# PE step order and PSUM accumulators of the CIN phase: two alternating banks shared by both CIN layers and the output terms

A Trainium2 kernel in raw Bass, reviewed for correctness before it was run.

## The reference

~~~python
import numpy as np
import jax
import jax.numpy as jnp
def _softmax(x, axis=-1):
    return jax.nn.softmax(x, axis=axis)
def _gelu(x):
    return jax.nn.gelu(x, approximate=True)
def _silu(x):
    return jax.nn.silu(x)
def _sigmoid(x):
    return jax.nn.sigmoid(x)
def _layernorm(x, axis=-1, eps=1e-05):
    m = jnp.mean(x, axis=axis, keepdims=True)
    v = jnp.var(x, axis=axis, keepdims=True)
    return (x - m) / jnp.sqrt(v + eps)
def _scatter_add(tgt, idx, src, axis=0):
    return tgt.at[idx].add(src)
def _segment_sum(src, seg, n):
    return jax.ops.segment_sum(src, seg, n)
kernel_name = 'mk_rec_standalone_d1_rec_r8_aa93ec'
def setup_inputs(seed: int=0):
    np.random.seed(seed)
    _w = jnp.asarray
    def _rec_inputs():
        import jax
        import jax.numpy as jnp
        _rk = jax.random.key(seed)
        r_dense = -0.000171701 + 0.999137 * jax.random.normal(jax.random.fold_in(_rk, 1), (2048, 13), jnp.float32)
        r_sparse = jnp.stack([jax.random.randint(jax.random.fold_in(jax.random.fold_in(_rk, 2), 0), (2048,), 0, 9998, jnp.int32), jax.random.randint(jax.random.fold_in(jax.random.fold_in(_rk, 2), 1), (2048,), 2, 1250, jnp.int32), jax.random.randint(jax.random.fold_in(jax.random.fold_in(_rk, 2), 2), (2048,), 9, 9998, jnp.int32), jax.random.randint(jax.random.fold_in(jax.random.fold_in(_rk, 2), 3), (2048,), 2, 9995, jnp.int32), jax.random.randint(jax.random.fold_in(jax.random.fold_in(_rk, 2), 4), (2048,), 1, 9995, jnp.int32), jax.random.randint(jax.random.fold_in(jax.random.fold_in(_rk, 2), 5), (2048,), 1, 1250, jnp.int32), jax.random.randint(jax.random.fold_in(jax.random.fold_in(_rk, 2), 6), (2048,), 0, 9999, jnp.int32), jax.random.randint(jax.random.fold_in(jax.random.fold_in(_rk, 2), 7), (2048,), 0, 1250, jnp.int32), jax.random.randint(jax.random.fold_in(jax.random.fold_in(_rk, 2), 8), (2048,), 5, 9997, jnp.int32), jax.random.randint(jax.random.fold_in(jax.random.fold_in(_rk, 2), 9), (2048,), 1, 9999, jnp.int32), jax.random.randint(jax.random.fold_in(jax.random.fold_in(_rk, 2), 10), (2048,), 1, 9995, jnp.int32), jax.random.randint(jax.random.fold_in(jax.random.fold_in(_rk, 2), 11), (2048,), 2, 9997, jnp.int32), jax.random.randint(jax.random.fold_in(jax.random.fold_in(_rk, 2), 12), (2048,), 1, 9999, jnp.int32), jax.random.randint(jax.random.fold_in(jax.random.fold_in(_rk, 2), 13), (2048,), 2, 9995, jnp.int32), jax.random.randint(jax.random.fold_in(jax.random.fold_in(_rk, 2), 14), (2048,), 6, 1250, jnp.int32), jax.random.randint(jax.random.fold_in(jax.random.fold_in(_rk, 2), 15), (2048,), 0, 1250, jnp.int32), jax.random.randint(jax.random.fold_in(jax.random.fold_in(_rk, 2), 16), (2048,), 1, 9997, jnp.int32), jax.random.randint(jax.random.fold_in(jax.random.fold_in(_rk, 2), 17), (2048,), 2, 9996, jnp.int32), jax.random.randint(jax.random.fold_in(jax.random.fold_in(_rk, 2), 18), (2048,), 4, 1250, jnp.int32), jax.random.randint(jax.random.fold_in(jax.random.fold_in(_rk, 2), 19), (2048,), 3, 9993, jnp.int32), jax.random.randint(jax.random.fold_in(jax.random.fold_in(_rk, 2), 20), (2048,), 2, 9993, jnp.int32), jax.random.randint(jax.random.fold_in(jax.random.fold_in(_rk, 2), 21), (2048,), 2, 1250, jnp.int32), jax.random.randint(jax.random.fold_in(jax.random.fold_in(_rk, 2), 22), (2048,), 6, 1250, jnp.int32), jax.random.randint(jax.random.fold_in(jax.random.fold_in(_rk, 2), 23), (2048,), 0, 9999, jnp.int32), jax.random.randint(jax.random.fold_in(jax.random.fold_in(_rk, 2), 24), (2048,), 4, 9999, jnp.int32), jax.random.randint(jax.random.fold_in(jax.random.fold_in(_rk, 2), 25), (2048,), 0, 9999, jnp.int32)], axis=1)
        return (r_dense, r_sparse)
    r_dense, r_sparse = _rec_inputs()
    def _L0_rec_setup():
        import jax, jax.numpy as jnp
        import numpy as np
        B, M, V, E, ND = (512, 26, 1250, 32, 13)
        CIN_LAYERS = (128, 128)
        DEEP = (1024, 512, 256)
        DEEP_IN = M * E + ND
        CIN_CORES = sum((h - h // 2 for h in CIN_LAYERS))
        def _xdeepfm(sparse, dense, tables, lin_sparse_w, lin_dense_w, conv1_w, conv1_b, conv2_w, conv2_b, cin_w, cin_b, W1, b1, W2, b2, W3, b3, deep_w, deep_b, bias):
            feat_idx = jnp.arange(M)
            emb = tables[feat_idx, sparse]
            linear_out = lin_sparse_w[feat_idx, sparse].sum(-1) + dense @ lin_dense_w
            x0 = emb
            xk = emb
            res = []
            for w, bb in ((conv1_w, conv1_b), (conv2_w, conv2_b)):
                h = xk.shape[1]
                hp = jnp.einsum('bhd,bmd->bhmd', xk, x0).reshape(-1, h * M, E)
                xn = jax.nn.sigmoid(jnp.einsum('oi,bid->bod', w, hp) + bb[None, :, None])
                half = xn.shape[1] // 2
                xk = xn[:, :half]
                res.append(xn[:, half:])
            cin_feat = jnp.concatenate(res, axis=1).sum(-1)
            cin_out = (cin_feat @ cin_w + cin_b)[:, 0]
            deep_x = jnp.concatenate([emb.reshape(-1, M * E), dense], axis=-1)
            h1 = jnp.tanh(deep_x @ W1 + b1)
            h2 = jnp.tanh(h1 @ W2 + b2)
            h3 = jnp.tanh(h2 @ W3 + b3)
            deep_out = (h3 @ deep_w + deep_b)[:, 0]
            return linear_out + cin_out + deep_out + bias[0]
        key = jax.random.key(seed)
        ks = jax.random.split(key, 20)
        def n(k, shp, s=0.05):
            return jax.random.normal(k, shp, dtype=jnp.float32) * s
        inp = {}
        inp['sparse'] = jax.random.randint(ks[0], (B, M), 0, V)
        inp['dense'] = jax.random.normal(ks[1], (B, ND), dtype=jnp.float32)
        inp['tables'] = n(ks[2], (M, V, E))
        inp['lin_sparse_w'] = n(ks[3], (M, V))
        inp['lin_dense_w'] = n(ks[4], (ND,))
        inp['conv1_w'] = n(ks[5], (CIN_LAYERS[0], M * M))
        inp['conv1_b'] = jnp.zeros((CIN_LAYERS[0],), jnp.float32)
        inp['conv2_w'] = n(ks[6], (CIN_LAYERS[1], CIN_LAYERS[0] // 2 * M))
        inp['conv2_b'] = jnp.zeros((CIN_LAYERS[1],), jnp.float32)
        inp['cin_w'] = n(ks[7], (CIN_CORES, 1))
        inp['cin_b'] = jnp.zeros((1,), jnp.float32)
        dims = [DEEP_IN] + list(DEEP)
        inp['W1'] = n(ks[8], (dims[0], dims[1]))
        inp['b1'] = jnp.zeros((dims[1],), jnp.float32)
        inp['W2'] = n(ks[9], (dims[1], dims[2]))
        inp['b2'] = jnp.zeros((dims[2],), jnp.float32)
        inp['W3'] = n(ks[10], (dims[2], dims[3]))
        inp['b3'] = jnp.zeros((dims[3],), jnp.float32)
        inp['deep_w'] = n(ks[11], (dims[3], 1))
        inp['deep_b'] = jnp.zeros((1,), jnp.float32)
        inp['bias'] = jnp.zeros((1,), jnp.float32)
        return inp
    _L0_rec_all = _L0_rec_setup()
    _L0_rec_in = {k: v for k, v in _L0_rec_all.items() if k in ('tables', 'lin_sparse_w', 'lin_dense_w', 'conv1_w', 'conv1_b', 'conv2_w', 'conv2_b', 'cin_w', 'cin_b', 'W1', 'b1', 'W2', 'b2', 'W3', 'b3', 'deep_w', 'deep_b', 'bias')}
    del _L0_rec_all
    return {'r_dense': r_dense, 'r_sparse': r_sparse, 'L0_rec_tables': _L0_rec_in['tables'], 'L0_rec_lin_sparse_w': _L0_rec_in['lin_sparse_w'], 'L0_rec_lin_dense_w': _L0_rec_in['lin_dense_w'], 'L0_rec_conv1_w': _L0_rec_in['conv1_w'], 'L0_rec_conv1_b': _L0_rec_in['conv1_b'], 'L0_rec_conv2_w': _L0_rec_in['conv2_w'], 'L0_rec_conv2_b': _L0_rec_in['conv2_b'], 'L0_rec_cin_w': _L0_rec_in['cin_w'], 'L0_rec_cin_b': _L0_rec_in['cin_b'], 'L0_rec_W1': _L0_rec_in['W1'], 'L0_rec_b1': _L0_rec_in['b1'], 'L0_rec_W2': _L0_rec_in['W2'], 'L0_rec_b2': _L0_rec_in['b2'], 'L0_rec_W3': _L0_rec_in['W3'], 'L0_rec_b3': _L0_rec_in['b3'], 'L0_rec_deep_w': _L0_rec_in['deep_w'], 'L0_rec_deep_b': _L0_rec_in['deep_b'], 'L0_rec_bias': _L0_rec_in['bias']}
def reference(r_dense, r_sparse, L0_rec_tables, L0_rec_lin_sparse_w, L0_rec_lin_dense_w, L0_rec_conv1_w, L0_rec_conv1_b, L0_rec_conv2_w, L0_rec_conv2_b, L0_rec_cin_w, L0_rec_cin_b, L0_rec_W1, L0_rec_b1, L0_rec_W2, L0_rec_b2, L0_rec_W3, L0_rec_b3, L0_rec_deep_w, L0_rec_deep_b, L0_rec_bias):
    import jax
    import jax.numpy as jnp
    def _L0_rec_ref(sparse, dense, tables, lin_sparse_w, lin_dense_w, conv1_w, conv1_b, conv2_w, conv2_b, cin_w, cin_b, W1, b1, W2, b2, W3, b3, deep_w, deep_b, bias):
        import jax, jax.numpy as jnp
        import numpy as np
        B, M, V, E, ND = (512, 26, 1250, 32, 13)
        CIN_LAYERS = (128, 128)
        DEEP = (1024, 512, 256)
        DEEP_IN = M * E + ND
        CIN_CORES = sum((h - h // 2 for h in CIN_LAYERS))
        def _xdeepfm(sparse, dense, tables, lin_sparse_w, lin_dense_w, conv1_w, conv1_b, conv2_w, conv2_b, cin_w, cin_b, W1, b1, W2, b2, W3, b3, deep_w, deep_b, bias):
            feat_idx = jnp.arange(M)
            emb = tables[feat_idx, sparse]
            linear_out = lin_sparse_w[feat_idx, sparse].sum(-1) + dense @ lin_dense_w
            x0 = emb
            xk = emb
            res = []
            for w, bb in ((conv1_w, conv1_b), (conv2_w, conv2_b)):
                h = xk.shape[1]
                hp = jnp.einsum('bhd,bmd->bhmd', xk, x0).reshape(-1, h * M, E)
                xn = jax.nn.sigmoid(jnp.einsum('oi,bid->bod', w, hp) + bb[None, :, None])
                half = xn.shape[1] // 2
                xk = xn[:, :half]
                res.append(xn[:, half:])
            cin_feat = jnp.concatenate(res, axis=1).sum(-1)
            cin_out = (cin_feat @ cin_w + cin_b)[:, 0]
            deep_x = jnp.concatenate([emb.reshape(-1, M * E), dense], axis=-1)
            h1 = jnp.tanh(deep_x @ W1 + b1)
            h2 = jnp.tanh(h1 @ W2 + b2)
            h3 = jnp.tanh(h2 @ W3 + b3)
            deep_out = (h3 @ deep_w + deep_b)[:, 0]
            return linear_out + cin_out + deep_out + bias[0]
        return _xdeepfm(sparse, dense, tables, lin_sparse_w, lin_dense_w, conv1_w, conv1_b, conv2_w, conv2_b, cin_w, cin_b, W1, b1, W2, b2, W3, b3, deep_w, deep_b, bias)
    y = _L0_rec_ref(r_sparse, r_dense, L0_rec_tables, L0_rec_lin_sparse_w, L0_rec_lin_dense_w, L0_rec_conv1_w, L0_rec_conv1_b, L0_rec_conv2_w, L0_rec_conv2_b, L0_rec_cin_w, L0_rec_cin_b, L0_rec_W1, L0_rec_b1, L0_rec_W2, L0_rec_b2, L0_rec_W3, L0_rec_b3, L0_rec_deep_w, L0_rec_deep_b, L0_rec_bias)
    return y
_drawn_inputs = setup_inputs
def setup_inputs(seed=0):
    import zlib
    import numpy as np
    out = dict(_drawn_inputs(seed))
    spreads = {'L0_rec_conv1_b': (0.0, 0.408),
     'L0_rec_conv2_b': (0.0, 0.344),
     'L0_rec_b1': (0.0, 0.8),
     'L0_rec_b2': (0.0, 0.8),
     'L0_rec_b3': (0.0, 0.8)}
    factors = {'r_dense': 3.433,
     'L0_rec_tables': 8.0,
     'L0_rec_lin_sparse_w': 4.042,
     'L0_rec_lin_dense_w': 4.359,
     'L0_rec_conv1_w': 8.0,
     'L0_rec_conv2_w': 8.0,
     'L0_rec_W1': 2.692,
     'L0_rec_W3': 3.826,
     'L0_rec_deep_w': 2.855}
    for name, (base, spread) in spreads.items():
        noise = np.random.default_rng([zlib.crc32(name.encode()), seed]).standard_normal(out[name].shape)
        drawn = base * np.exp(spread * noise) if base else spread * noise
        out[name] = jnp.asarray(drawn.astype(out[name].dtype))
    for name, factor in factors.items():
        out[name] = (out[name] * factor).astype(out[name].dtype)
    return out
~~~

## The kernel before

This version passed the check below.

Parts that the change does not touch are left out, as marked.

~~~python
from contextlib import ExitStack
import numpy as np
import concourse.bass as bass
from concourse import mybir
F32 = mybir.dt.float32
F32R = mybir.dt.float32r
I32 = mybir.dt.int32
ALU = mybir.AluOpType
ACT = mybir.ActivationFunctionType
AX_X = mybir.AxisListType.X
P = 128
B, M, V, D, ND = 2048, 26, 1250, 32, 13
ROW = D + 1
TILES = B // P
STEP_D = 8
STEPS = D // STEP_D
Q = STEP_D // 2
COLS = STEP_D * P
CHUNK = 512
H = 64
PAIRS = M // 2
K1 = 3
NU = PAIRS + K1
F1N, F2N, F3N = 1024, 512, 256
KD = 7
DEEP_ROWS = M * ROW + ND
LAST_E = M * ROW - (KD - 1) * P
LAST_K = LAST_E + ND
X_LOADS = 2 * (KD + 1)
X_LOADED_AT = range(F1N // P, F1N // P + 4)
GROUPS = B // CHUNK
QUARTER = P // 4
PAIR_ROWS = ((1, slice(QUARTER, 3 * QUARTER)), (0, slice(0, QUARTER)), (0, slice(3 * QUARTER, P)))
def second_of_pair(p):
    return int(QUARTER <= p < 3 * QUARTER)
ACCS = [(0, m) for m in range(F1N // P)] + [(1, m) for m in range(F2N // P)] + [(2, m) for m in range(F3N // P)]
LAYER_ROWS = (KD, F1N // P, F2N // P)
HIDDEN = (F1N + F2N) // P
assert len(ACCS) % 2 == 0
PER_GROUP = 16
ORDER = [0, 1, 2, 3, 8, 4, 5, 6, 9, 7, 10, 11, 12]
BY_PE = (3, 4, 9, 10)
assert sorted(ORDER) == list(range(PAIRS))
COPIED = ((0,), (1, 2), (5, 6), (7, 8), (11, 12))
BY_DMA = tuple(n for ns in COPIED for n in ns)
assert sorted(BY_PE + BY_DMA) == list(range(PAIRS))
STEP_WORK = (
    ("fill", (("K", 0), ("K", 1), ("K", 2))),
    ("of_last", (8, 9, 10)),
    ("fill", (("D", 0), ("D", 1))),
    ("of_last", (11, 12)),
    ("first", 0),
    ("fill", (3, 4)),
    ("of_this", (0, 1, 2)),
    ("first", 1),
    ("fill", (9, 10)),
    ("of_this", (3, 4, 5, 6, 7)),
)
LEFT = tuple(n for kind, what in STEP_WORK if kind == "of_last" for n in what)
DEEP_PARTS = range(0, 3), range(3, KD - 1), range(KD - 1, KD)
TURNS = (0,), (1, 2)
SLOTS = 3
PRO_FILLS = 6
DUMPS = 2
HALF_DUMPS = 3
DEEP_STEP = 1
def step_fills(sl, ahead):
    fills = [use for kind, what in STEP_WORK if kind == "fill" for use in what]
    if ahead == 0 and sl == STEPS - 1:
        fills = [use for use in fills if not is_k(use)]
    if ahead == 0 or sl != DEEP_STEP:
        fills = [use for use in fills if not is_d(use)]
    return fills
def is_k(use):
    return isinstance(use, tuple) and use[0] == "K"
def is_d(use):
    return isinstance(use, tuple) and use[0] == "D"
def is_product(use):
    return isinstance(use, int)
def group_of(n):
    return int(2 * ORDER[n] >= PER_GROUP)
assert all(group_of(n) != group_of(n + 1) for n in BY_PE if n + 1 in BY_PE)
def fill_at(sl, use, ahead):
    return sum(len(step_fills(i, ahead)) for i in range(sl)) + step_fills(sl, ahead).index(use)
def before(place, ahead):
    past = [(-1, use) for use in step_fills(STEPS - 1, 1)]
    here = [(sl, use) for sl in range(STEPS) for use in step_fills(sl, ahead)]
    return (past + here)[len(past) + place - SLOTS]
TILE_FILLS = sum(len(step_fills(sl, 1)) for sl in range(STEPS))
assert TILE_FILLS % SLOTS == 0 and PRO_FILLS % SLOTS == 0
AHEAD = 5, 12, 19
assert AHEAD[-1] <= M
ROW_LOADS = 4
FIRST_FIELDS = range(0, 12), range(12, 24), range(24, M)
# ... lines 95 to 103 left out
def build(nc, table, sparse, dense_t, lin_dense, pair_a, pair_b, diag_ab, w2rows, conv1_b, conv2_b,
          cin_w, scalars, W1, b1, W2, b2, W3, b3, deep_w, select, ident_f, out):
    with ExitStack() as ctx:
        def sb(name, shape, dt=F32):
            return ctx.enter_context(nc.sbuf_tensor(name, shape, dt))
        def pb(name, shape, dt=F32):
            return ctx.enter_context(nc.psum_tensor(name, shape, dt))
        def sem(name):
            return ctx.enter_context(nc.semaphore(name))
# ... lines 113 to 134 left out
        IDX_N = TILES * M
# ... lines 136 to 143 left out
        def sc(name, shape, dt=F32):
            return cin.enter_context(nc.sbuf_tensor(name, shape, dt))
# ... lines 146 to 150 left out
        sel = sc("sel", [P, NU, P], F32R)
        w1s = sc("w1s", [P, K1, P])
        w2s = sc("w2s", [P, PAIRS, H])
        sq = [sc(f"sq{k}", [P, COLS]) for k in range(K1)]
        hp = [sc(f"hp{i}", [P, COLS]) for i in range(len(BY_PE))]
        xb_all = sc("xb", [P, len(BY_DMA) * COLS])
# ... lines 157 to 160 left out
        dense_lo = [xb[7 + i][0:ND, :].bitcast(F32R) for i in range(2)]
        x0t = [sc(f"x0t{i}", [P, CHUNK], F32R) for i in range(STEPS)]
        xk = [sc(f"xk{i}", [P, COLS]) for i in range(2)]
        r1 = sc("r1", [P, STEPS + 1, CHUNK])
        r2 = sc("r2", [P, STEPS + 1, CHUNK])
        cin.close()
        w_hi.append(sb("w_hi1", [P, F1N // P, P], F32R))
        w_lo.append(sb("w_lo1", [P, F1N // P, P], F32R))
        h_raw = [sb(f"h_raw{i}", [P, CHUNK]) for i in range(2)]
        h_hi = sb("h_hi", [P, HIDDEN, CHUNK], F32R)
        h_lo = sb("h_lo", [P, HIDDEN, CHUNK], F32R)
        h3 = sb("h3", [P, F3N // P, B])
        bc = [pb(f"bc{i}", [P, COLS]) for i in range(SLOTS)]
        xn = pb("xn", [P, CHUNK])
        y2 = pb("y2", [P, CHUNK])
        x0_rows = nc.dram_tensor("x0_rows", (TILES, M * ROW, P), F32, kind="Internal").ap()
        dense_halves = nc.dram_tensor("dense_halves", (2, ND, B), F32, kind="Internal").ap()
        x0_halves = nc.dram_tensor("x0_halves", (TILES, 2, M * ROW, P), F32, kind="Internal").ap()
        idx_loaded = [sem(f"idx_loaded{i}") for i in range(2)]
        ident_loaded = sem("ident_loaded")
        sel_loaded = sem("sel_loaded")
        w1_loaded = sem("w1_loaded")
        w2_loaded = sem("w2_loaded")
        deep_loaded = sem("deep_loaded")
        end_loaded = sem("end_loaded")
        w_loaded = [sem(f"w_loaded{i}") for i in range(2)]
        iota_done = sem("iota_done")
# ... lines 188 to 197 left out
        gathered = sem("gathered")
        lin_done = sem("lin_done")
        x0_loaded = [sem(f"x0_loaded{i}") for i in range(2)]
        deep_rounded = sem("deep_rounded")
# ... lines 202 to 228 left out
        out_ready = sem("out_ready")
        row_ready = sem("row_ready")
        stored = sem("stored")
        ALL_STEPS = TILES * STEPS
        def filled_by(t, sl, use, ahead):
            return t * TILE_FILLS + (PRO_FILLS + fill_at(sl, use, ahead) + 1)
        def slot_of(sl, use, ahead):
            return fill_at(sl, use, ahead) % SLOTS
        def squared_by(s, k):
            return s * K1 + (K1 + k + 1)
        def multiplied_by(s, n):
            return s * PAIRS + (n + 1)
        def contracted_by(s, n):
            return s * PAIRS + (n + 1)
        def k_contracted_by(s, c):
            return s * 2 + (2 + c + 1)
        def product(n):
            return hp[BY_PE.index(n)] if n in BY_PE else xb[BY_DMA.index(n)]
        GATHERED = 16 * M
        DEEP_N = len(DEEP_PARTS)
        FOLDS = 2
        SUMS = STEPS - 1 + FOLDS
        def over_tiles(eng, tile):
            tile(0, True, 2)
            with eng.Fori(1, TILES - 2) as t:
                tile(t, False, 2)
            tile(TILES - 2, False, 1)
            tile(TILES - 1, False, 0)
        N_ACC = len(ACCS)
        def over_groups(eng, group):
            group(0, True, False)
            with eng.Fori(1, GROUPS - 1) as g:
                group(g, False, False)
            group(GROUPS - 1, False, True)
        def rows_of(ks):
            return slice(0, LAST_E if ks[-1] == KD - 1 else P)
        def x_tile(k):
            return slice(0, LAST_K if k == KD - 1 else P)
        def weights_by(g, a):
            return g * (16 * N_ACC // 2) + 16 * (a // 2 + 1)
        block = ctx.enter_context(nc.Block())
        IDENT_LOADED, SEL_LOADED, W1_LOADED, W2_LOADED, DEEP_LOADED, END_LOADED = 16, 32, 64, 48, 64, 112
        FIRST_HALVES, FIRST_ROWS = 80, 48
        def load_rows(eng, t, sl, c):
            first = sl * STEP_D + c * Q
            for half in range(2):
                rows = x0_halves[bass.ds(t, 1), half, :, :].rearrange("t (m e) b -> (t m) e b", e=ROW)
                start = H * c + half
                eng.dma_start(x0t[sl][start:start + 2 * M:2, :].bitcast(F32),
                              rows[:, first:first + Q, :].rearrange("m d b -> m (d b)")).then_inc(x0_loaded[sl % 2], 16)
        W1_STEPS = 6
        @block.sync
        def _(sp):
            idx = sparse.rearrange("(t p) m -> p t m", p=P)
            for i, ts in enumerate((slice(0, 1), slice(1, TILES))):
                sp.dma_start(raw_idx[:, ts, :], idx[:, ts, :]).then_inc(idx_loaded[i], 16)
            sp.dma_start(idf[:, :], ident_f).then_inc(ident_loaded, 16)
            for i in range(2):
                half = slice(i * NU // 2, (i + 1) * NU // 2)
                sp.dma_start(hp[i][:, :].rearrange("p (u o) -> p u o", o=P), select[:, half, :]).then_inc(sel_loaded, 16)
            for dst, src in ((bias1[:, :], conv1_b.rearrange("(p o) -> p o", o=1)), (w1a, pair_a), (w1b, pair_b),
                             (diag_w, diag_ab)):
                sp.dma_start(dst, src).then_inc(w1_loaded, 16)
            sp.dma_start(w2s[:, :, :], w2rows).then_inc(w2_loaded, 16)
            for c in range(2):
                sp.dma_start(bias2[H * c:H * c + H, :], conv2_b[H:2 * H].rearrange("(p o) -> p o", o=1)).then_inc(w2_loaded, 16)
            for dst, src in ((dense_rows[:, :], dense_t),
                             (bd1[:, :], b1), (bd2[:, :], b2), (bd3[:, :], b3)):
                sp.dma_start(dst, src).then_inc(deep_loaded, 16)
            for dst, src in ((wdo[:, :], deep_w),
                             (cw1[0:H, :], cin_w[0:H, :]), (cw1[H:P, :], cin_w[0:H, :]),
# ... lines 300 to 302 left out
                             (sc3[:, :], scalars)):
                sp.dma_start(dst, src).then_inc(end_loaded, 16)
            def load_weights(a):
                layer, m = ACCS[a]
# ... lines 307 to 310 left out
            for i in range(2):
                cols = slice(i * COLS, (i + 1) * COLS)
                sp.dma_start(dense_halves[0, :, cols], dense_hi[i].bitcast(F32)).then_inc(dense_dumped, 16)
                sp.dma_start(dense_halves[1, :, cols], dense_lo[i].bitcast(F32)).then_inc(dense_dumped, 16)
            def hold():
                sp.sem_inc(sp_held, 1)
# ... lines 317 to 348 left out
            def load_x(g, part, parts):
# ... lines 350 to 357 left out
                for dst, src in loads[part * X_LOADS // parts:(part + 1) * X_LOADS // parts]:
                    sp.dma_start(dst, src).then_inc(x_loaded, 16)
            def spread_by_dma(t, sl, i):
                ns = COPIED[i]
                at = BY_DMA.index(ns[0])
                fields = x0_rows[bass.ds(t, 1), :, :].rearrange("t (m e) b -> t m e b", e=ROW)
                for f, parts in PAIR_ROWS:
# ... lines 365 to 367 left out
                    dst = xb_all[parts, at * COLS:(at + len(ns)) * COLS].rearrange("p (m c) -> p m c", c=COLS)
                    sp.dma_start(dst, rows).then_inc(spread[i], 16)
            def tile(t, is_first, ahead):
                for sl in range(STEPS):
# ... lines 372 to 409 left out
            over_groups(sp, deep_group)
            sp.wait_ge(row_ready, 1)
            sp.dma_start(out.rearrange("(g n) -> g n", n=CHUNK),
                         orow[0:32 * (GROUPS - 1) + 1:32, :]).then_inc(stored, 16)
            sp.wait_ge(stored, 16)
        @block.gpsimd
        def _(pool):
            nc.gpsimd.iota(field_base, [[0, TILES], [V, M]], base=0, channel_multiplier=0).then_inc(iota_done, 1)
            for x in x0t:
                nc.gpsimd.memset(x[:, :].bitcast(F32), 0.0).then_inc(pads_cleared, 1)
# ... lines 420 to 431 left out
            def add_up(t, sl, r, step, read, each, out_sum):
# ... lines 433 to 435 left out
                if sl > 1:
                    pool.wait_ge(step, t * SUMS + (sl - 1))
                nc.gpsimd.tensor_tensor(total, r[:, 0, :] if sl == 1 else total, r[:, sl, :], ALU.add).then_inc(step, 1)
                if sl == STEPS - 1:
                    pool.wait_ge(step, t * SUMS + (STEPS - 1))
# ... lines 441 to 448 left out
            def free_emb(t, dense_turned):
                pool.wait_ge(filled, dense_turned)
                pool.wait_ge(lin_done, t + 1)
                stage(t + 1)
            def tile(t, is_first, ahead):
# ... lines 454 to 482 left out
        def _(dve):
# ... lines 484 to 502 left out
            nc.vector.tensor_reduce(diag, diag_w.rearrange("p (o m) -> p o m", o=P), AX_X, ALU.add).then_inc(w1_step, 1)
            nc.vector.tensor_tensor(w1s[:, :, :], w1a, w1b, ALU.add).then_inc(w1_step, 1)
            dve.wait_ge(w1_step, 2)
            nc.vector.tensor_scalar(w1s[:, :, :], w1s[:, :, :], 0.5, None, ALU.mult).then_inc(w1_step, 1)
            dve.wait_ge(w1_step, 3)
            nc.vector.tensor_scalar(diag, diag, -0.5, None, ALU.mult).then_inc(w1_step, 1)
            dve.wait_ge(w1_step, 4)
            nc.vector.tensor_scalar(w1s[0:M, 0, :], w1s[0:M, 0, :], 4.0, None, ALU.mult).then_inc(w1_step, 1)
            dve.wait_ge(w1_step, 5)
            nc.vector.tensor_tensor(w1s[0:M, 0, :], w1s[0:M, 0, :], diag, ALU.add).then_inc(w1_step, 1)
            dve.wait_ge(end_loaded, END_LOADED)
            nc.vector.tensor_reduce(bias_out[:, :], sc3[:, :], AX_X, ALU.add).then_inc(bias_summed, 1)
            def sum_linear(t):
                nc.vector.tensor_reduce(lin_sum[:, bass.ds(t, 1)], emb[:, 0:M, D], AX_X, ALU.add).then_inc(lin_done, 1)
            def lower_deep(ks):
                rows, ks = rows_of(ks), slice(ks[0], ks[-1] + 1)
                nc.vector.tensor_tensor(deep_halves[rows, 1, ks, :], deep_t[rows, ks, :],
                                        deep_halves[rows, 0, ks, :], ALU.subtract).then_inc(deep_lowered, 1)
            def lower_w(g, a):
                dve.wait_ge(w_high, g * N_ACC + (a + 1))
# ... lines 523 to 558 left out
            over_tiles(dve, tile)
            dve.wait_ge(r1_step, TILES * SUMS)
            dve.wait_ge(r2_step, TILES * SUMS)
            def deep_group(g, is_first, is_last):
                for a in range(N_ACC):
                    if not (is_last and a == N_ACC - 1):
                        lower_w(g, a + 1)
                    if a < HIDDEN:
                        dve.wait_ge(h_high, g * HIDDEN + (a + 1))
                        nc.vector.tensor_tensor(h_lo[:, a, :], h_raw[a % 2][:, :], h_hi[:, a, :], ALU.subtract).then_inc(h_low, 1)
            over_groups(dve, deep_group)
        @block.tensor
        def _(pe):
            def turn_deep(slot, ks):
                rows = emb[:, :, :].rearrange("p m e -> p (m e)")
                for at, k in enumerate(ks):
                    n = min(P, M * ROW - k * P)
                    last = nc.tensor.transpose(bc[slot][0:n, at * P:(at + 1) * P], rows[:, k * P:k * P + n], idf[:, :])
                last.then_inc(filled, 1)
            def spread_pair(n, slot, x):
                for c in range(2):
                    first = H * c + (H // 2) * group_of(n)
                    rows = slice(first, first + H // 2)
                    last = nc.tensor.matmul(bc[slot][:, c * CHUNK:(c + 1) * CHUNK], sel[rows, ORDER[n], :], x[rows, :],
                                            start=True, stop=True)
                last.then_inc(filled, 1)
            def spread_sum(k, slot, x):
                for c in range(2):
                    rows = slice(H * c, H * c + H)
                    last = nc.tensor.matmul(bc[slot][:, c * CHUNK:(c + 1) * CHUNK], sel[rows, PAIRS + k, :], x[rows, :],
                                            start=True, stop=True)
                last.then_inc(filled, 1)
            def contract_k(c):
                cols = slice(c * CHUNK, (c + 1) * CHUNK)
                for k in range(K1):
                    last = nc.tensor.matmul(xn[:, :], w1s[:, k, :], sq[k][:, cols], start=(k == 0), stop=(k == K1 - 1))
                last.then_inc(k_contracted, 1)
            def contract(n):
                src = product(n)
                for c in range(2):
                    last = nc.tensor.matmul(y2[H * c:H * c + H, :], w2s[:, ORDER[n], :], src[:, c * CHUNK:(c + 1) * CHUNK],
                                            start=(n == 0), stop=(n == PAIRS - 1))
                last.then_inc(contracted, 1)
            def slot_free(t, sl, use, is_first, ahead):
                place = fill_at(sl, use, ahead)
                if is_first and place < SLOTS:
                    pe.wait_ge(squared, place + 1)
                    return
                at, held = before(place, ahead)
                s = t * STEPS + at
                if is_product(held):
                    pe.wait_ge(multiplied, multiplied_by(s, held))
                elif is_k(held):
                    pe.wait_ge(squared, squared_by(s, held[1]))
                else:
                    pe.wait_ge(deep_rounded, t * DEEP_N + (DEEP_N + TURNS[held[1]][-1] + 1))
            def fill(t, sl, use, ahead):
                slot = slot_of(sl, use, ahead)
                s = t * STEPS + sl
                if is_product(use):
                    spread_pair(use, slot, x0t[sl])
                elif is_k(use):
                    if use[1] == 0:
                        pe.wait_ge(x0_loaded[(sl + 1) % 2], (t * (STEPS // 2) + ((sl + 1) // 2 + 1)) * (16 * ROW_LOADS))
                    spread_sum(use[1], slot, x0t[(sl + 1) % STEPS])
                else:
                    if use[1] == 0:
                        pe.wait_ge(gathered, t * GATHERED + GATHERED)
                    turn_deep(slot, [k for part in TURNS[use[1]] for k in DEEP_PARTS[part]])
            pe.wait_ge(ident_loaded, IDENT_LOADED)
            for i, ks in enumerate(DEEP_PARTS):
                pe.wait_ge(first_gathered[i], 16 * len(FIRST_FIELDS[i]))
                turn_deep(i, ks)
            pe.wait_ge(sel_rounded, 2)
            pe.wait_ge(x0_loaded[0], 16 * ROW_LOADS)
            for k in range(K1):
                pe.wait_ge(deep_rounded, k + 1)
                spread_sum(k, k, x0t[0])
            pe.wait_ge(w1_step, W1_STEPS)
            pe.wait_ge(squared, K1)
            contract_k(0)
            pe.wait_ge(xn_read, 1)
            contract_k(1)
            pe.wait_ge(w2_loaded, W2_LOADED)
            def add_term(w, x, start=False, stop=False):
                for g in range(GROUPS):
                    last = nc.tensor.matmul(xn[32 * g:32 * g + 1, 0:CHUNK], w, x[:, g * CHUNK:(g + 1) * CHUNK],
                                            start=start, stop=stop, skip_group_check=True)
                return last
            def add_linear():
                for c in range(CHUNK // P):
                    for g in range(GROUPS):
                        t = g * (CHUNK // P) + c
                        nc.tensor.matmul(xn[32 * g:32 * g + 1, c * P:(c + 1) * P], lin_sum[:, t:t + 1], idf[:, :],
                                         start=False, stop=False, skip_group_check=True)
            def tile(t, is_first, ahead):
                for sl in range(STEPS):
                    s = t * STEPS + sl
                    start = is_first and sl == 0
                    final = ahead == 0 and sl == STEPS - 1
                    there = step_fills(sl, ahead)
                    for kind, what in STEP_WORK:
                        if kind == "fill":
                            uses = [use for use in what if use in there]
                            for use in uses:
                                if not is_d(use):
                                    slot_free(t, sl, use, is_first, ahead)
                            for use in uses:
                                if is_d(use):
                                    slot_free(t, sl, use, is_first, ahead)
                                fill(t, sl, use, ahead)
                        elif kind == "of_last" and not start:
                            for n in what:
                                pe.wait_ge(multiplied, multiplied_by(s - 1, n))
                                contract(n)
                            if final and what[-1] == PAIRS - 1:
                                pe.wait_ge(xn_read, ALL_STEPS * 2)
                                pe.wait_ge(end_loaded, END_LOADED)
                                pe.wait_ge(lin_done, TILES)
                                add_term(cwd[:, :], dense_rows, start=True)
                                add_linear()
                        elif kind == "of_this":
                            if what[0] == 0 and not start:
                                pe.wait_ge(y2_read, s)
                            for n in what:
                                pe.wait_ge(multiplied, multiplied_by(s, n))
                                contract(n)
                        elif kind == "first" and not final:
                            if what == 0:
                                pe.wait_ge(squared, squared_by(s, K1 - 1))
                            pe.wait_ge(xn_read, s * 2 + (2 + what))
                            contract_k(what)
                    if final:
                        pe.wait_ge(r1_step, TILES * SUMS)
                        add_term(cw1[:, :], sum1)
                        for n in LEFT:
                            pe.wait_ge(multiplied, multiplied_by(s, n))
                            contract(n)
            over_tiles(pe, tile)
            def deep_group(g, is_first, is_last):
                for a, (layer, m) in enumerate(ACCS):
                    pe.wait_ge(w_high, g * N_ACC + (a + 1))
                    pe.wait_ge(w_low, g * N_ACC + (a + 1))
                    if not (is_first and a < 2):
                        pe.wait_ge(act_done, g * N_ACC + (a - 1))
                    rows = LAYER_ROWS[layer]
                    for k in range(rows):
                        part = x_tile(k) if layer == 0 else slice(0, P)
                        if layer == 0:
                            hi, lo, at = x_hi, x_lo, k
                            if m == 0 and k == 0:
                                pe.wait_ge(x_loaded, g * (16 * X_LOADS) + 16 * X_LOADS)
                        else:
                            hi, lo, at = h_hi, h_lo, (layer - 1) * (F1N // P) + k
                            if m == 0:
                                pe.wait_ge(h_high, g * HIDDEN + (at + 1))
                                pe.wait_ge(h_low, g * HIDDEN + (at + 1))
                        for i, (w, x) in enumerate(((w_hi, hi), (w_lo, hi), (w_hi, lo))):
                            last = nc.tensor.matmul(bc[a % 2][:, 0:CHUNK], w[a % 2][part, k, :], x[part, at, :],
                                                    start=(k == 0 and i == 0), stop=(k == rows - 1 and i == 2))
                    last.then_inc(acc_ready, 1)
            over_groups(pe, deep_group)
            pe.wait_ge(r2_step, TILES * SUMS)
            add_term(cw2[:, :], sum2)
            pe.wait_ge(act_done, GROUPS * N_ACC)
            for k in range(F3N // P):
                last = add_term(wdo[:, k:k + 1], h3[:, k, :], stop=(k == F3N // P - 1))
            last.then_inc(out_ready, 1)
        @block.scalar
        def _(act):
# ... lines 729 to 733 left out
            for i in range(2):
                nc.scalar.activation(dense_hi[i], dense_rows[:, i * COLS:(i + 1) * COLS], ACT.Copy).then_inc(dense_rounded, 1)
            act.wait_ge(w1_loaded, W1_LOADED)
            nc.scalar.activation(xk[0][:, 0:1], bias1[:, :], ACT.Sigmoid)
            def upper_w(g, a):
                act.wait_ge(w_loaded[a % 2], weights_by(g, a))
                ks = slice(0, LAYER_ROWS[ACCS[a % N_ACC][0]])
                nc.scalar.activation(w_hi[a % 2][:, ks, :], w_raw[a % 2][:, ks, :], ACT.Copy).then_inc(w_high, 1)
            upper_w(0, 0)
            def turned_deep(slot, part, first_k):
                ks = DEEP_PARTS[part]
                rows = rows_of(ks)
                at = (ks[0] - first_k) * P
                src = bc[slot][rows, at:at + len(ks) * P].rearrange("p (k b) -> p k b", b=P)
                nc.scalar.activation(deep_t[rows, ks[0]:ks[-1] + 1, :], src, ACT.Copy).then_inc(deep_copied, 1)
                nc.scalar.activation(deep_halves[rows, 0, ks[0]:ks[-1] + 1, :], src, ACT.Copy).then_inc(deep_rounded, 1)
            def square(k, slot):
                nc.scalar.activation(sq[k][:, :], bc[slot][:, :], ACT.Square).then_inc(squared, 1)
            def read_xn(slot, sl, c):
                cols = slice(c * CHUNK, (c + 1) * CHUNK)
                nc.scalar.activation(xk[slot][0:H, cols], xn[0:H, :], ACT.Sigmoid, bias=bias1[0:H, :])
                nc.scalar.activation(xk[slot][H:P, cols], xn[0:H, :], ACT.Sigmoid, bias=bias1[0:H, :]).then_inc(xk_made, 1)
                nc.scalar.activation(r1[H * c:H * c + H, sl, :], xn[H:P, :], ACT.Sigmoid, bias=bias1[H:P, :]).then_inc(xn_read, 1)
            def read_y2(s, sl):
                act.wait_ge(contracted, s * PAIRS + PAIRS)
                nc.scalar.activation(r2[:, sl, :], y2[:, :], ACT.Sigmoid, bias=bias2[:, :]).then_inc(y2_read, 1)
            act.wait_ge(ident_loaded, IDENT_LOADED)
            for i in range(DEEP_N):
                act.wait_ge(filled, i + 1)
                turned_deep(i, i, DEEP_PARTS[i][0])
            act.wait_ge(first_halves, FIRST_HALVES)
            act.sem_inc(act_held, 1)
            for sl in range(2):
                load_rows(act, 0, sl, 1)
            for k in range(K1):
                act.wait_ge(filled, 3 + k + 1)
                square(k, k)
            for c in range(2):
# ... lines 772 to 774 left out
            def tile(t, is_first, ahead):
                for sl in range(STEPS):
# ... lines 777 to 779 left out
                    for kind, what in STEP_WORK:
                        if kind == "fill":
                            for use in what:
                                if is_k(use) and use in there:
                                    act.wait_ge(filled, filled_by(t, sl, use, ahead))
                                    act.wait_ge(k_contracted, k_contracted_by(s - 1, 1))
                                    square(use[1], slot_of(sl, use, ahead))
                                if is_d(use) and use in there:
                                    act.wait_ge(filled, filled_by(t, sl, use, ahead))
                                    if use[1] == 0:
                                        if is_first:
                                            act.wait_ge(first_rows, FIRST_ROWS)
                                        else:
                                            act.wait_ge(dumped, t * (16 * DUMPS))
                                            act.wait_ge(halves_dumped, t * (16 * HALF_DUMPS))
                                    for part in TURNS[use[1]]:
                                        turned_deep(slot_of(sl, use, ahead), part, DEEP_PARTS[TURNS[use[1]][0]][0])
                        elif kind == "of_last" and what[-1] == PAIRS - 1 and not start:
                            if sl == 1 and not is_first:
                                act.wait_ge(r2_step, t * SUMS - (SUMS - 1))
                            if sl == STEPS - 1 and not is_first:
                                act.wait_ge(r2_step, t * SUMS - (SUMS - (STEPS - 1)))
                            read_y2(s - 1, (sl - 1) % STEPS)
                        elif kind == "first" and ("K", 0) in there:
                            if what == 1 and (sl < 2 or ahead > 0):
                                if sl == 2:
                                    act.wait_ge(halves_dumped, t * (16 * HALF_DUMPS) + 16 * HALF_DUMPS)
                                    act.sem_inc(act_held, 1)
                                for c in range(2):
                                    load_rows(act, t + (sl + 2) // STEPS, (sl + 2) % STEPS, c)
                            act.wait_ge(k_contracted, k_contracted_by(s, what))
                            if what == 0:
                                act.wait_ge(multiplied, s * PAIRS + 1)
                                if sl == STEPS - 1:
                                    act.wait_ge(r1_step, t * SUMS + 1)
                                if sl == 1 and not is_first:
                                    act.wait_ge(r1_step, t * SUMS - (SUMS - (STEPS - 1)))
                            read_xn((sl + 1) % 2, (sl + 1) % STEPS, what)
            over_tiles(act, tile)
            read_y2(ALL_STEPS - 1, STEPS - 1)
            act.wait_ge(r1_step, TILES * SUMS)
            act.wait_ge(r2_step, TILES * SUMS)
            def deep_group(g, is_first, is_last):
                for a, (layer, m) in enumerate(ACCS):
                    base = g * N_ACC
                    if not (is_last and a == N_ACC - 1):
                        if not (is_first and a == 0):
                            act.wait_ge(acc_ready, base + a)
                        upper_w(g, a + 1)
                    act.wait_ge(acc_ready, base + (a + 1))
                    bias = (bd1, bd2, bd3)[layer][:, m:m + 1]
                    if a >= HIDDEN:
                        nc.scalar.activation(h3[:, m, bass.ds(g * CHUNK, CHUNK)], bc[a % 2][:, 0:CHUNK], ACT.Tanh,
                                             bias=bias).then_inc(act_done, 1)
                    else:
                        if not (is_first and a < 2):
                            act.wait_ge(h_low, g * HIDDEN + (a - 1))
                        nc.scalar.activation(h_raw[a % 2][:, :], bc[a % 2][:, 0:CHUNK], ACT.Tanh, bias=bias).then_inc(act_done, 1)
                        act.wait_ge(act_done, base + (a + 1))
                        nc.scalar.activation(h_hi[:, a, :], h_raw[a % 2][:, :], ACT.Copy).then_inc(h_high, 1)
            over_groups(act, deep_group)
            act.wait_ge(bias_summed, 1)
            act.wait_ge(out_ready, 1)
            rows = slice(0, 32 * (GROUPS - 1) + 1)
            nc.scalar.activation(orow[rows, :], xn[rows, :], ACT.Identity, bias=bias_out[rows, :]).then_inc(row_ready, 1)
def kernel(r_dense, r_sparse, L0_rec_tables, L0_rec_lin_sparse_w, L0_rec_lin_dense_w, L0_rec_conv1_w,
           L0_rec_conv1_b, L0_rec_conv2_w, L0_rec_conv2_b, L0_rec_cin_w, L0_rec_cin_b, L0_rec_W1, L0_rec_b1,
           L0_rec_W2, L0_rec_b2, L0_rec_W3, L0_rec_b3, L0_rec_deep_w, L0_rec_deep_b, L0_rec_bias):
    import concourse.bacc as _bacc
    from concourse import mybir as _mybir
    from concourse.bass_utils import run_bass_kernel_spmd as _run
    f = np.asarray
    table = np.concatenate([f(L0_rec_tables).reshape(M * V, D), f(L0_rec_lin_sparse_w).reshape(M * V, 1)], axis=1)
    conv1 = f(L0_rec_conv1_w)
    w1t = np.concatenate([conv1.T, np.zeros((1, P), np.float32)])
    row_a = np.full((P, K1), M * M)
    row_b = np.full((P, K1), M * M)
    select = np.zeros((2, 2, PER_GROUP, 2, NU, P), np.float32)
    for (k, p), (h, m) in feature_pairs().items():
# ... lines 859 to 861 left out
        for field in (h, m):
            select[:, field // PER_GROUP, field % PER_GROUP, :, PAIRS + k, p] = 1
    for j in range(PAIRS):
        for p in range(P):
            field = 2 * j + second_of_pair(p)
            select[:, field // PER_GROUP, field % PER_GROUP, :, j, p] = 1
    by_field = conv1.reshape(P, M, M)
    by_pair = f(L0_rec_conv2_w)[H:].reshape(H, H, PAIRS, 2)
    w2 = np.stack([by_pair[:, p % H, :, second_of_pair(p)].T for p in range(P)])
    deep1 = np.zeros((KD * P, F1N), np.float32)
# ... lines 872 to 875 left out
    ins = {
# ... lines 877 to 881 left out
        "scalars": np.tile(np.concatenate([f(L0_rec_cin_b), f(L0_rec_deep_b), f(L0_rec_bias)]), (P, 1)),
# ... lines 883 to 888 left out
    for name, a in ins.items():
        a = np.ascontiguousarray(a)
        arrays[name] = a
        args.append(nc.dram_tensor(name, a.shape, _mybir.dt.from_np(a.dtype), kind="ExternalInput").ap())
    args.append(nc.dram_tensor("result", (B,), _mybir.dt.float32, kind="ExternalOutput").ap())
# ... lines 894 to 897 left out
~~~

## The change

The two fixed accumulators `xn` and `y2` become a pair `acc[0]`, `acc[1]` whose roles alternate with the step. The two first-layer contractions of a step then go to different banks and issue back to back, without waiting for ScalarE to empty one bank in between. The second-layer products 0 to 7 are contracted together at the end of the step, in the bank of the first half. ScalarE issues the next row loads before the two reads, and the final output terms gather in the bank that the last step leaves free.

~~~diff
--- before.py
+++ after.py
@@ -48,14 +48,13 @@
     ("fill", (("K", 0), ("K", 1), ("K", 2))),
     ("of_last", (8, 9, 10)),
     ("fill", (("D", 0), ("D", 1))),
     ("of_last", (11, 12)),
+    ("fill", (3, 4)),
     ("first", 0),
-    ("fill", (3, 4)),
-    ("of_this", (0, 1, 2)),
     ("first", 1),
     ("fill", (9, 10)),
-    ("of_this", (3, 4, 5, 6, 7)),
+    ("of_this", (0, 1, 2, 3, 4, 5, 6, 7)),
 )
 LEFT = tuple(n for kind, what in STEP_WORK if kind == "of_last" for n in what)
 DEEP_PARTS = range(0, 3), range(3, KD - 1), range(KD - 1, KD)
 TURNS = (0,), (1, 2)
@@ -170,10 +169,10 @@
         h_hi = sb("h_hi", [P, HIDDEN, CHUNK], F32R)
         h_lo = sb("h_lo", [P, HIDDEN, CHUNK], F32R)
         h3 = sb("h3", [P, F3N // P, B])
         bc = [pb(f"bc{i}", [P, COLS]) for i in range(SLOTS)]
-        xn = pb("xn", [P, CHUNK])
-        y2 = pb("y2", [P, CHUNK])
+        acc = [pb(f"acc{i}", [P, CHUNK]) for i in range(2)]
+        terms = acc[(STEPS - 2) % 2]
         x0_rows = nc.dram_tensor("x0_rows", (TILES, M * ROW, P), F32, kind="Internal").ap()
         dense_halves = nc.dram_tensor("dense_halves", (2, ND, B), F32, kind="Internal").ap()
         x0_halves = nc.dram_tensor("x0_halves", (TILES, 2, M * ROW, P), F32, kind="Internal").ap()
         idx_loaded = [sem(f"idx_loaded{i}") for i in range(2)]
@@ -241,8 +240,10 @@
         def contracted_by(s, n):
             return s * PAIRS + (n + 1)
         def k_contracted_by(s, c):
             return s * 2 + (2 + c + 1)
+        def first_acc(sl, c):
+            return acc[(sl + c) % 2]
         def product(n):
             return hp[BY_PE.index(n)] if n in BY_PE else xb[BY_DMA.index(n)]
         GATHERED = 16 * M
         DEEP_N = len(DEEP_PARTS)
@@ -587,17 +588,17 @@
                     rows = slice(H * c, H * c + H)
                     last = nc.tensor.matmul(bc[slot][:, c * CHUNK:(c + 1) * CHUNK], sel[rows, PAIRS + k, :], x[rows, :],
                                             start=True, stop=True)
                 last.then_inc(filled, 1)
-            def contract_k(c):
+            def contract_k(c, acc_k):
                 cols = slice(c * CHUNK, (c + 1) * CHUNK)
                 for k in range(K1):
-                    last = nc.tensor.matmul(xn[:, :], w1s[:, k, :], sq[k][:, cols], start=(k == 0), stop=(k == K1 - 1))
+                    last = nc.tensor.matmul(acc_k[:, :], w1s[:, k, :], sq[k][:, cols], start=(k == 0), stop=(k == K1 - 1))
                 last.then_inc(k_contracted, 1)
-            def contract(n):
+            def contract(n, acc_y):
                 src = product(n)
                 for c in range(2):
-                    last = nc.tensor.matmul(y2[H * c:H * c + H, :], w2s[:, ORDER[n], :], src[:, c * CHUNK:(c + 1) * CHUNK],
+                    last = nc.tensor.matmul(acc_y[H * c:H * c + H, :], w2s[:, ORDER[n], :], src[:, c * CHUNK:(c + 1) * CHUNK],
                                             start=(n == 0), stop=(n == PAIRS - 1))
                 last.then_inc(contracted, 1)
             def slot_free(t, sl, use, is_first, ahead):
                 place = fill_at(sl, use, ahead)
@@ -635,22 +636,21 @@
                 pe.wait_ge(deep_rounded, k + 1)
                 spread_sum(k, k, x0t[0])
             pe.wait_ge(w1_step, W1_STEPS)
             pe.wait_ge(squared, K1)
-            contract_k(0)
-            pe.wait_ge(xn_read, 1)
-            contract_k(1)
+            for c in range(2):
+                contract_k(c, first_acc(-1, c))
             pe.wait_ge(w2_loaded, W2_LOADED)
             def add_term(w, x, start=False, stop=False):
                 for g in range(GROUPS):
-                    last = nc.tensor.matmul(xn[32 * g:32 * g + 1, 0:CHUNK], w, x[:, g * CHUNK:(g + 1) * CHUNK],
+                    last = nc.tensor.matmul(terms[32 * g:32 * g + 1, 0:CHUNK], w, x[:, g * CHUNK:(g + 1) * CHUNK],
                                             start=start, stop=stop, skip_group_check=True)
                 return last
             def add_linear():
                 for c in range(CHUNK // P):
                     for g in range(GROUPS):
                         t = g * (CHUNK // P) + c
-                        nc.tensor.matmul(xn[32 * g:32 * g + 1, c * P:(c + 1) * P], lin_sum[:, t:t + 1], idf[:, :],
+                        nc.tensor.matmul(terms[32 * g:32 * g + 1, c * P:(c + 1) * P], lin_sum[:, t:t + 1], idf[:, :],
                                          start=False, stop=False, skip_group_check=True)
             def tile(t, is_first, ahead):
                 for sl in range(STEPS):
                     s = t * STEPS + sl
@@ -669,32 +669,34 @@
                                 fill(t, sl, use, ahead)
                         elif kind == "of_last" and not start:
                             for n in what:
                                 pe.wait_ge(multiplied, multiplied_by(s - 1, n))
-                                contract(n)
-                            if final and what[-1] == PAIRS - 1:
-                                pe.wait_ge(xn_read, ALL_STEPS * 2)
-                                pe.wait_ge(end_loaded, END_LOADED)
-                                pe.wait_ge(lin_done, TILES)
-                                add_term(cwd[:, :], dense_rows, start=True)
-                                add_linear()
+                                contract(n, acc[(sl - 1) % 2])
                         elif kind == "of_this":
-                            if what[0] == 0 and not start:
-                                pe.wait_ge(y2_read, s)
+                            if what[0] == 0:
+                                pe.wait_ge(xn_read, s * 2 + (2 if final else 3))
                             for n in what:
                                 pe.wait_ge(multiplied, multiplied_by(s, n))
-                                contract(n)
+                                contract(n, acc[sl % 2])
                         elif kind == "first" and not final:
                             if what == 0:
                                 pe.wait_ge(squared, squared_by(s, K1 - 1))
-                            pe.wait_ge(xn_read, s * 2 + (2 + what))
-                            contract_k(what)
+                            if what == 0:
+                                pe.wait_ge(xn_read, s * 2 + 2)
+                            elif not start:
+                                pe.wait_ge(y2_read, s)
+                            contract_k(what, first_acc(sl, what))
                     if final:
+                        pe.wait_ge(y2_read, s)
+                        pe.wait_ge(end_loaded, END_LOADED)
+                        pe.wait_ge(lin_done, TILES)
+                        add_term(cwd[:, :], dense_rows, start=True)
+                        add_linear()
                         pe.wait_ge(r1_step, TILES * SUMS)
                         add_term(cw1[:, :], sum1)
                         for n in LEFT:
                             pe.wait_ge(multiplied, multiplied_by(s, n))
-                            contract(n)
+                            contract(n, acc[sl % 2])
             over_tiles(pe, tile)
             def deep_group(g, is_first, is_last):
                 for a, (layer, m) in enumerate(ACCS):
                     pe.wait_ge(w_high, g * N_ACC + (a + 1))
@@ -749,15 +751,16 @@
                 nc.scalar.activation(deep_halves[rows, 0, ks[0]:ks[-1] + 1, :], src, ACT.Copy).then_inc(deep_rounded, 1)
             def square(k, slot):
                 nc.scalar.activation(sq[k][:, :], bc[slot][:, :], ACT.Square).then_inc(squared, 1)
             def read_xn(slot, sl, c):
+                xn = first_acc(sl - 1, c)
                 cols = slice(c * CHUNK, (c + 1) * CHUNK)
                 nc.scalar.activation(xk[slot][0:H, cols], xn[0:H, :], ACT.Sigmoid, bias=bias1[0:H, :])
                 nc.scalar.activation(xk[slot][H:P, cols], xn[0:H, :], ACT.Sigmoid, bias=bias1[0:H, :]).then_inc(xk_made, 1)
                 nc.scalar.activation(r1[H * c:H * c + H, sl, :], xn[H:P, :], ACT.Sigmoid, bias=bias1[H:P, :]).then_inc(xn_read, 1)
             def read_y2(s, sl):
                 act.wait_ge(contracted, s * PAIRS + PAIRS)
-                nc.scalar.activation(r2[:, sl, :], y2[:, :], ACT.Sigmoid, bias=bias2[:, :]).then_inc(y2_read, 1)
+                nc.scalar.activation(r2[:, sl, :], acc[sl % 2][:, :], ACT.Sigmoid, bias=bias2[:, :]).then_inc(y2_read, 1)
             act.wait_ge(ident_loaded, IDENT_LOADED)
             for i in range(DEEP_N):
                 act.wait_ge(filled, i + 1)
                 turned_deep(i, i, DEEP_PARTS[i][0])
@@ -800,9 +803,9 @@
                             if sl == STEPS - 1 and not is_first:
                                 act.wait_ge(r2_step, t * SUMS - (SUMS - (STEPS - 1)))
                             read_y2(s - 1, (sl - 1) % STEPS)
                         elif kind == "first" and ("K", 0) in there:
-                            if what == 1 and (sl < 2 or ahead > 0):
+                            if what == 0 and (sl < 2 or ahead > 0):
                                 if sl == 2:
                                     act.wait_ge(halves_dumped, t * (16 * HALF_DUMPS) + 16 * HALF_DUMPS)
                                     act.sem_inc(act_held, 1)
                                 for c in range(2):
@@ -840,9 +843,9 @@
             over_groups(act, deep_group)
             act.wait_ge(bias_summed, 1)
             act.wait_ge(out_ready, 1)
             rows = slice(0, 32 * (GROUPS - 1) + 1)
-            nc.scalar.activation(orow[rows, :], xn[rows, :], ACT.Identity, bias=bias_out[rows, :]).then_inc(row_ready, 1)
+            nc.scalar.activation(orow[rows, :], terms[rows, :], ACT.Identity, bias=bias_out[rows, :]).then_inc(row_ready, 1)
 def kernel(r_dense, r_sparse, L0_rec_tables, L0_rec_lin_sparse_w, L0_rec_lin_dense_w, L0_rec_conv1_w,
            L0_rec_conv1_b, L0_rec_conv2_w, L0_rec_conv2_b, L0_rec_cin_w, L0_rec_cin_b, L0_rec_W1, L0_rec_b1,
            L0_rec_W2, L0_rec_b2, L0_rec_W3, L0_rec_b3, L0_rec_deep_w, L0_rec_deep_b, L0_rec_bias):
     import concourse.bacc as _bacc
~~~

## The check

The check is the build for the chip, then a run in the instruction-level simulator with its race detector on. The run must end, and the outputs must be finite and agree with the reference within bounds. The ways it can end:

A. it passes
B. a data race: two accesses to the same memory (SBUF, PSUM or DRAM) that nothing orders, a PSUM bank conflict among them
C. a semaphore race: a wait that different increments can meet, or an increment or clear that is not ordered with a wait and can change what the wait sees
D. deadlock or hang: instructions wait on each other for ever, whether the build finds the cycle, the simulator stops, or the run times out
E. NaN or inf turns up in an output or on the way
F. wrong values: finite, but they differ from the reference by more than the check allows
G. a read of memory that was never written or still holds another tile's data, or an access out of bounds
H. the build refuses the kernel: no space, an operand or instruction that the hardware rules do not allow, or a check of the builder such as low-precision accumulation
I. the chip stops the program with an error

## The review, before the run

**PSUM banks (most changed).** `bc` takes six banks and `acc` two, eight in all, as before. At step s (sl = s % 4), let A = `acc[sl % 2]` and B the other bank.

- F0 writes A. Its previous contents are chunk 1 of step s-1. Prologue reads count 2 and each step adds 2, so `xn_read, s*2 + 2` covers that read.
- F1 writes B, which held y2 of step s-1. `of_last` closes that group earlier in the same step. ScalarE's `read_y2(s - 1, ...)` raises `y2_read` to s, and F1 waits for s.
- Products 0 to 7 start a group in A. The wait `s*2 + 3` is exactly the read of chunk 0.
- Next step, `of_last` uses `acc[(sl - 1) % 2]`, which is still A. F0 of s+1 writes B after `2(s+1)+2 = 2s+4`, the read of chunk 1.

ScalarE reads one bank while PE writes the other throughout, so no bank conflict appears.

**Start.** The prologue writes chunk 0 to `acc[1]` and chunk 1 to `acc[0]`, both unused before. At step 0, F0 waits for `xn_read >= 2`, which covers both prologue reads. F1 therefore needs no `y2_read` wait. `read_xn` uses `first_acc(sl - 1, c)`. For sl = 3 it is called with target step 0, and (-1+c) % 2 equals (3+c) % 2, so reader and writer agree.

**End.** In the final step sl = 3 there is no F0 or F1. `of_this` uses `acc[1]`, last read as chunk 1 of step s-1 and covered by `2s+2`. `terms` is `acc[0]`, which held y2 of step s-1. `pe.wait_ge(y2_read, s)` precedes `add_term(..., start=True)`. LEFT continues in `acc[1]`, and the last `read_y2` reads `acc[3 % 2]`. Rows of `terms` between the four live partitions hold older finite data, as `xn` did.

**Accumulation groups.** Each group closes before the next opens in that bank. The halves of `contract` sit in different quadrants. `terms` and the open y2 group are in different banks.

**Slots of `bc`.** The fill order K, D, (3,4), (9,10) is unchanged, so `fill_at` and `before` still hold. In a step without D before the final one, fills 3 and 4 wait for the squares of K0 and K1. With D, they wait for K2's square and D0's `deep_rounded`. ScalarE does all of these before its F0 work. Fill 10 waits for `multiplied(s, 3)`, which needs no contraction of step s in the code shown.

**Moved `load_rows`.** It overwrites `x0t[(sl+2) % 4]`, last read by fills 9 and 10 of step s-2. ScalarE has already waited for `filled` of K2 of step s, which is later in PE order. `x0_loaded[sl % 2]` gets new increments only after PE's wait on its previous value, taken before K0 of step s-1. The `halves_dumped` wait and `act_held` increment move together.

**Circular waits (least trust).** Two new edges are looked at here. Contractions 0 to 2 now wait for ScalarE's chunk 0 read, and at sl = 2 that read now follows `act.wait_ge(halves_dumped, ...)`. A cycle needs SP to issue the halves dump only after waiting for a contraction 0 to 7 of the same step 2. SP's tile body is not shown. The dump's data come from the D fills at `DEEP_STEP = 1`, so a dump in step 1 or ahead of step 2's copies is natural. Waits on step 1's products, 8 to 12 included, are harmless, because PE performs those before F0 of step 2 without ScalarE's read. The other ScalarE waits, `multiplied(s, 0)` and `r1_step`, lead back to earlier steps.

**Counts.** `k_contracted` may now run two ahead of ScalarE's wait. One engine raises it in order, so the waits stay unambiguous. `xn_read` and `y2_read` keep one producer and the same order.

**Phase change.** The last ScalarE read still waits for every contraction, which follows all spreads and the sum1 term. Buffers reused by the deep phase are released as before.

**Numerics.** Operands and the order within each CIN sum are unchanged.

Chances: A 0.85, B 0.04, C 0.02, D 0.06, E 0.005, F 0.01, G 0.005, H 0.01, I 0.00.

Forecast: A

## The result

The version passed the check. It also gave the right result on a Trainium2 chip.

## An earlier try

An earlier version of this change failed with a data race:

~~~text
PsumBankConflict: PSUM bank conflict (core 0): PE WRITE(acc1) and the earlier Activation READ(acc1) both use PSUM bank 7, partitions 64-95, and nothing orders them: the earlier instruction is Activation instruction #992 and engine PE is only synchronized with Activation instructions through #991. Two engines may not access one 2048-byte PSUM bank within the same 32-partition quadrant at the same time, reads included and whether or not their bytes overlap (here partitions 64-127 on Activation and 64-127 on PE): the bank is one single-ported RAM per partition and the hardware does not arbitrate. On trn2 the NEFF runs to completion and NRT reports TRAINIUM_NC_ERROR_TYPE_PSUM_COLLISION (NRT_EXEC_COMPLETED_WITH_ERR, code 1004), a colliding read can return corrupted data and a colliding Activation or DVE write is mostly dropped; measured for every pairing of a PE write, an Activation read or write and a DVE read or write in one block, clean across quadrants and across banks. Order the two with a semaphore wait, or put them on different banks. (neuron-cc's scheduler fences such pairs, in a pass concourse does not run; Tile serializes the accesses to each PSUM bank.)
[cut]
~~~

From that version to this one:

~~~diff
--- before.py
+++ after.py
@@ -666,20 +666,20 @@
                             for use in uses:
                                 if is_d(use):
                                     slot_free(t, sl, use, is_first, ahead)
                                 fill(t, sl, use, ahead)
                         elif kind == "of_last" and not start:
                             for n in what:
                                 pe.wait_ge(multiplied, multiplied_by(s - 1, n))
                                 contract(n, acc[(sl - 1) % 2])
                         elif kind == "of_this":
-                            if what[0] == 0 and not final:
-                                pe.wait_ge(xn_read, s * 2 + 3)
+                            if what[0] == 0:
+                                pe.wait_ge(xn_read, s * 2 + (2 if final else 3))
                             for n in what:
                                 pe.wait_ge(multiplied, multiplied_by(s, n))
                                 contract(n, acc[sl % 2])
                         elif kind == "first" and not final:
                             if what == 0:
                                 pe.wait_ge(squared, squared_by(s, K1 - 1))
                             if what == 0:
                                 pe.wait_ge(xn_read, s * 2 + 2)
                             elif not start:
~~~

## Why

**The place the earlier try broke: the final step.** `TILES` is 16 and `STEPS` is 4, so the last step is s = 63 with sl = 3. The second-layer group then opens in `acc[sl % 2]`, which is `acc[1]`. One step earlier, at sl = 2, `first_acc(2, 1)` put first-layer chunk 1 in the same bank, and ScalarE reads it there.

In every other step PE has already waited for that read before F0, in `pe.wait_ge(xn_read, s * 2 + 2)`. The final step has no F0 (`kind == "first" and not final`). The earlier try also guarded the `of_this` wait with `and not final`, so PE had no `xn_read` wait at all there.

The detector reported `PE WRITE(acc1)` against `Activation READ(acc1)`, partitions 64-127 on both engines. That fits `contract` with c = 1 against `xn[H:P, :]`, the one read of `read_xn` that raises `xn_read`. The two reads of `xn[0:H, :]` come earlier, and the second of them raises `xk_made`. They are probably ordered through the products, but the DVE wait is among the lines left out.

The printed difference between the two versions is this one wait: `pe.wait_ge(xn_read, s * 2 + (2 if final else 3))`. It settles the cause.

**The count in that wait.** `xn_read` gets 2 increments in the prologue and 2 in each of steps 0 to 62, so 128 in all. For s = 63, `s * 2 + 2` is 128. Merely deleting `and not final` would have asked for 129, which nobody supplies, and PE would have stood still (not run).

**Other steps, first half bank.** The group of products 0 to 7 opens in the bank of chunk 0 of the same step. The value `s * 2 + 3` is exactly that read. With `+ 2`, PE could open the group while ScalarE still reads chunk 0 (not run).

**Other steps, second half bank.** After step 0, F1 writes the bank that held y2 of step s-1. PE closes that group in `of_last`, and `pe.wait_ge(y2_read, s)` waits for its reader. Waiting only for `s * 2 + 2` would not do. In ScalarE's order the read that reaches that count precedes `read_y2(s - 1, ...)` (not run).

**Output terms.** `terms` is `acc[(STEPS - 2) % 2]`, that is `acc[0]`, which last held y2 of step 62. `pe.wait_ge(y2_read, s)` stands before `add_term(cwd[:, :], dense_rows, start=True)`. By then products 0 to 7 of step 63 form an open group in `acc[1]`.

The Trainium skill's page "PSUM — Partial Sum Buffer" says a first matmul clears the written-bits over its whole bank in the quadrants it writes, then overwrites its output and sets the bits of the columns it wrote. With `terms` in `acc[1]`, the `start=True` term would have overwritten the open sums in rows 0, 32, 64 and 96, and the products in `LEFT` would then have been added to the terms in those rows (not run).

**Reader and writer agree on the bank.** Both use `first_acc`. `read_xn` passes `sl - 1` of the target step. At the wrap the target is 0 and `(-1 + c) % 2` equals `(3 + c) % 2`.

**Moved row loads.** ScalarE issues them after its squares of the same step. PE's last spreads from the overwritten `x0t` tile were two steps earlier.

**Not settled.** SP's and DVE's tile bodies are partly left out. That no cycle of waits exists rests on the passing run, not on a full reading. No run removed any other wait alone, and no timing is shown.

## On a chip

The chip returned the right result, so values are no longer open for the data that were run; speed is, since nothing shown gives a time. The Trainium skill's page "PSUM — Partial Sum Buffer" says the hardware neither arbitrates nor stalls on a bank conflict, and that near the edge of the overlap a read can be wrong without an error, so the detector's ordering check says more than one clean run.

## The review in hindsight

The forecast of a pass was right. The step that decided it was the count at the end: "`of_this` uses `acc[1]`, last read as chunk 1 of step s-1 and covered by `2s+2`." This is the very access on which the earlier try failed, and the review closed it with the right bank, read and value.

The sentence "ScalarE reads one bank while PE writes the other throughout" is looser than it looks. The alternation does not give it; the waits do, and the final step shows a write into a bank just being read once its wait is missing.

The least trust went to a possible circular wait at sl = 2 through SP's lines that are left out. That was a fair doubt on unseen code, and the run closed it. The visible code had a narrower edge in the final step, where 128 is enough and 129 would never come. The review used the 128 side without saying how close the other was.

## What to carry to other kernels

When two PSUM roles with their own banks are merged into alternating banks, list for each bank who held it last, and find the wait that covers that holder's reader. Do the first and last trips separately: a step that is skipped there takes its wait with it, and a later instruction may have been leaning on that wait. Check the replacement wait against the total number of increments as well as against the hazard. Keep a matmul that starts a new group out of any bank and quadrant where another group is still open.
